# A change to a kernel

A Trainium2 kernel in Tile. Each change is traced through the code before it is run; then its result is given, and at the end why.

## The inputs

From the reference program:

~~~python
kernel_name = 'mk_recurrent_d1_jaxref_r4_6f8e87'
~~~

The reference program's inputs, by name, type and shape:

~~~text
L0_attn_x: float32 [4, 512, 512]
L0_attn_w_qkv: float32 [512, 1536]
L0_attn_w_out: float32 [512, 512]
L0_attn_q_gamma: float32 [32]
L0_attn_k_gamma: float32 [32]
L0_ffn_wq_gate: int32 [1408, 512]
L0_ffn_s_gate: float32 [1408]
L0_ffn_wq_up: int32 [1408, 512]
L0_ffn_s_up: float32 [1408]
L0_ffn_wq_down: int32 [512, 1408]
L0_ffn_s_down: float32 [512]
~~~

## The kernel

This version passes the check below. Parts that the changes do not touch are left out, as marked.

~~~python
from contextlib import ExitStack
import numpy as np
import concourse.bass as bass
import concourse.tile as tile
from concourse import mybir
from concourse.bass import ts
from concourse.masks import make_identity
from concourse._compat import with_exitstack
F32 = mybir.dt.float32
F32R = mybir.dt.float32r
BF16 = mybir.dt.bfloat16
U32 = mybir.dt.uint32
I32 = mybir.dt.int32
AF = mybir.ActivationFunctionType
ALU = mybir.AluOpType
AX = mybir.AxisListType
PSUM = bass.MemoryType.PSUM
P = 128
B, N, D = 4, 512, 512
NH, HD = 16, 32
HID = 1408
NT = N // P
NC = D // P
NF = HID // P
HPG = P // HD
LN_EPS = 1e-5
RMS_EPS = 1e-6
THETA = 10000.0
ZERO_POINT = 128.0
BIG = 1e30
EXACT_MAX = 256.0 - ZERO_POINT
def rope_table():
    exponent = np.arange(0, HD, 2, dtype=np.float32) / np.float32(HD)
    inv_freq = np.float32(1.0) / np.float32(THETA) ** exponent
    freqs = np.arange(N, dtype=np.float32)[:, None] * inv_freq[None, :]
    emb = np.concatenate((freqs, freqs), axis=-1)
    sign = np.where(np.arange(HD) < HD // 2, -1.0, 1.0).astype(np.float32)
    k = np.stack((np.cos(emb), np.sin(emb) * sign), axis=1)
    q = k * np.float32(-1.0 / np.sqrt(HD))
    return np.ascontiguousarray(np.stack((q, k), axis=1).astype(np.float32))
@with_exitstack
def interleaved(
    ctx: ExitStack,
    tc: tile.TileContext,
    x: bass.AP,
# ... lines 46 to 57 left out
    wide: bass.AP,
):
    nc = tc.nc
    xf = x.rearrange("b t d -> (b t) d")
    of = out.rearrange("b t d -> (b t) d")
    const = ctx.enter_context(tc.tile_pool(name="const", bufs=1))
    seq = ctx.enter_context(tc.tile_pool(name="seq", bufs=1))
    two = ctx.enter_context(tc.tile_pool(name="two", bufs=2))
    xp = ctx.enter_context(tc.tile_pool(name="xp", bufs=NT))
    pp = ctx.enter_context(tc.tile_pool(name="pp", bufs=6))
    ptp = ctx.enter_context(tc.tile_pool(name="ptp", bufs=4))
    qp = ctx.enter_context(tc.tile_pool(name="qp", bufs=NT))
    tp_ = ctx.enter_context(tc.tile_pool(name="tmp", bufs=3))
    wk = ctx.enter_context(tc.tile_pool(name="wk", bufs=3))
    small = ctx.enter_context(tc.tile_pool(name="small", bufs=4))
    ps_a = ctx.enter_context(tc.tile_pool(name="ps_a", bufs=4, space=PSUM))
    ps_t = ctx.enter_context(tc.tile_pool(name="ps_t", bufs=2, space=PSUM))
    ps_v = ctx.enter_context(tc.tile_pool(name="ps_v", bufs=1, space=PSUM))
    ps_d = ctx.enter_context(tc.tile_pool(name="ps_d", bufs=1, space=PSUM))
    ctx.enter_context(tc.manual_schedule())
    def work(name):
        return wk.tile([P, N], F32, tag="wk", name=name)
    def bank_a(name):
        return ps_a.tile([P, 512], F32, tag="a", name=name)
    def bank_t(name):
        return ps_t.tile([P, 512], F32, tag="t", name=name)
    def heads(a):
        return a.rearrange("p (h d) -> p h d", d=HD)
    def copy(scalar, dst, src):
        if scalar:
            nc.scalar.copy(dst, src)
        else:
            nc.vector.tensor_copy(dst, src)
    x_tiles = {}
    def load_x(b, t):
        xt = xp.tile([P, D], F32, tag="x", name=f"x_{b}_{t}")
        nc.sync.dma_start(xt, xf[ts(b * NT + t, P), :])
        x_tiles[b, t] = xt
    half = HD // 2
    first = NF - 3 * (NC - 1)
    chunks = [list(range(first))] + [list(range(first + 3 * g, first + 3 * g + 3)) for g in range(NC - 1)]
    FC = 3
    ident = const.tile([P, P], F32, name="ident")
# ... lines 101 to 103 left out
    gam = work("gam")[:, 0 : 4 * HD].rearrange("p (a c d) -> p a c d", a=2, c=2)
    for i, g in enumerate((q_gamma, k_gamma)):
        nc.scalar.dma_start(gam[:, i, 0, :], g.partition_broadcast(P))
    tab = const.tile([P, NT, 2, 2, HD], F32, name="tab")
    nc.scalar.dma_start(tab, rope.rearrange("(t p) a c d -> p t a c d", p=P))
    wqkv = const.tile([P, NC, 3, NC, P], F32, name="wqkv")
    def load_wqkv(groups):
        for c in range(NC):
            nc.sync.dma_start(
                wqkv[:, c, :, groups, :],
                w_qkv[ts(c, P), :].rearrange("p (i g d) -> p i g d", i=3, g=NC)[:, :, groups, :],
            )
    load_wqkv(slice(0, 1))
    mask = const.tile([P, N], F32, name="mask")
    nc.gpsimd.memset(mask, 0.0)
# ... lines 119 to 127 left out
    wout = const.tile([P, NC, D], F32, name="wout")
    oT = seq.tile([P, NC, N], F32, name="oT")
    wgT = const.tile([P, NC, HID], F32R, name="wgT")
    wuT = const.tile([P, NC, HID], F32R, name="wuT")
    wdT = const.tile([P, NF, D], F32R, name="wdT")
    scales = const.tile([P, 2 * NF], F32, name="scales")
    def load_scales():
        srow = work("srow")
        at = 0
        for s in (s_gate, s_up):
            n = s.shape[0] // P
            nc.sync.dma_start(srow[at : at + n, 0:P], s.rearrange("(c p) -> c p", p=P))
            at += n
        return srow, at
    sdown = const.tile([P, D], F32, name="sdown")
    def prepare_scales(srow, at):
        tp = bank_t("sps")
        nc.tensor.transpose(tp[:, 0:at], srow[0:at, 0:P], ident[0:at, 0:at])
        nc.vector.tensor_copy(scales, tp[:, 0:at])
    def prepare_table():
        for lo, hi in ((0, half), (half, 0)):
            nc.vector.tensor_copy(gam[:, :, 1, lo : lo + half], gam[:, :, 0, hi : hi + half])
        tab_f = tab.rearrange("p t a c d -> p t (a c d)")
        gam_f = gam.rearrange("p a c d -> p (a c d)")
        nc.vector.tensor_tensor(
            tab_f, tab_f, gam_f.unsqueeze(1).to_broadcast([P, NT, 4 * HD]), ALU.mult
        )
# ... lines 155 to 172 left out
    largest = const.tile([P, n_prep], F32, name="largest")
    loaded, turning, finished = [], [], set()
    rooms = [pp.tile([P, N], F32, tag="pr", name=f"room_{i}") for i in range(NC)]
    rooms += [wout[:, i, :] for i in range(NC)] + [oT[:, g, :] for g in range(1, NC)]
    now = [0]
    def load_weights(n):
        for _ in range(n):
            if todo and rooms:
                src, k, dst, name = todo.pop(0)
                room = rooms.pop(0)
                raw = room[:, : k * P]
                nc.sync.dma_start(raw.bitcast(U32), src.bitcast(U32))
                loaded.append((now[0], room, raw, k, dst, name))
    def turn_weights():
        _, room, raw, k, dst, name = loaded.pop(0)
        halves_ = raw.bitcast(BF16)
        n = k * P
        nc.scalar.copy(halves_[:, :n], raw.bitcast(U32))
        turned = halves_[:, n:].rearrange("p (c r) -> p c r", r=P)
        nc.sync.dma_start(turned, halves_[:, :n], transpose=True)
        turning.append((now[0], room, turned, k, dst, name))
    def finish_weights():
        _, room, turned, k, dst, name = turning.pop(0)
        i = len(finished)
        nc.vector.tensor_scalar(
            dst,
            turned,
            -ZERO_POINT,
            None,
            ALU.add,
            ALU.max,
            accum_out=largest[:, i : i + 1],
        )
        if len(finished) >= NC:
            rooms.append(room)
        finished.add(name)
    def weights(n=2):
        now[0] += 1
        for _ in range(n):
            if turning and now[0] - turning[0][0] >= 2:
                finish_weights()
        load_weights(n)
        for _ in range(n):
            if loaded and now[0] - loaded[0][0] >= 1:
                turn_weights()
    def find_wide():
        assert len(finished) == n_prep
        row = small.tile([P, 1], F32, tag="row", name="largest_row")
        nc.vector.tensor_reduce(row, largest, AX.X, ALU.max)
        tp = bank_t("largest_t")
        nc.tensor.transpose(tp[0:1, 0:P], row, ident)
        nc.vector.tensor_reduce(row[0:1, :], tp[0:1, 0:P], AX.X, ALU.max)
        nc.vector.tensor_single_scalar(wide, row[0:1, :], EXACT_MAX, ALU.is_ge)
    units = [(b, g) for b in range(B) for g in range(NC)]
    qT = seq.tile([P, N], F32, name="qT")
    kT = seq.tile([P, N], F32, name="kT")
    xnT = seq.tile([P, NC, N], F32, name="xnT")
    xh = seq.tile([P, NC, N], F32R, name="xh")
    xl = seq.tile([P, NC, N], F32R, name="xl")
    acc = seq.tile([P, NT, D], F32, name="acc")
    h = seq.tile([P, FC, 2, N], F32R, name="h")
    minus_half = const.tile([P, 2 * HPG], F32, name="minus_half")
    nc.gpsimd.memset(minus_half, -0.5)
    def inverse_root(dst, a, eps):
        nc.gpsimd.tensor_scalar_add(dst, a, eps)
        nc.gpsimd.tensor_tensor(dst, dst, minus_half[:, : dst.shape[-1]], ALU.pow)
    class Norm:
        def __init__(self, b):
            self.b = b
            self.mv = small.tile([P, NT, 2], F32, tag="mv", name=f"mv_{b}")
            self.rstd = small.tile([P, NT], F32, tag="ln_rstd", name=f"ln_rstd_{b}")
        def stats(self, t):
            st = small.tile([P, nc.vector.BN_STATS_DIM], F32, tag="st", name=f"st_{self.b}_{t}")
            nc.vector.bn_stats(st, x_tiles[self.b, t])
            nc.vector.bn_aggr(self.mv[:, t, :], st)
        def roots(self, ts_):
            inverse_root(self.rstd[:, ts_], self.mv[:, ts_, 1], LN_EPS)
        def apply(self, t):
            xt = x_tiles[self.b, t]
            nc.vector.tensor_scalar(
                xt, xt, self.mv[:, t, 0:1], self.rstd[:, t : t + 1], ALU.subtract, ALU.mult
            )
        def turn(self, t):
            tp = bank_t(f"xnt_{self.b}_{t}")
            for c in range(NC):
                nc.tensor.transpose(tp[:, ts(c, P)], x_tiles[self.b, t][:, ts(c, P)], ident)
            nc.scalar.copy(xnT[:, :, ts(t, P)], tp.rearrange("p (c r) -> p c r", r=P))
        def cut(self, t):
            cols = ts(t, P)
            nc.scalar.copy(xh[:, :, cols], xnT[:, :, cols])
            nc.gpsimd.tensor_tensor(
                xl[:, :, cols], xnT[:, :, cols], xh[:, :, cols].bitcast(F32), ALU.subtract
            )
    class Projection:
        def __init__(self, b, g):
            self.b, self.g = b, g
            self.v = two.tile([P, NT, P], F32, tag="v", name=f"v_{b}_{g}")
            self.banks, self.qk = {}, {}
        def product(self, t):
            bank = bank_a(f"qkv_{self.b}_{self.g}_{t}")[:, : 3 * P]
            for c in range(NC):
                nc.tensor.matmul(
                    bank.rearrange("p (i d) -> p i d", i=3),
                    lhsT=xnT[:, c, ts(t, P)],
                    rhs=wqkv[:, c, :, self.g, :],
                    start=(c == 0),
                    stop=(c == NC - 1),
                )
            self.banks[t] = bank
        def rotate(self, t):
            bank = self.banks[t]
            name = f"{self.b}_{self.g}_{t}"
            sq = tp_.tile([P, 2 * P], F32, tag="tmp", name=f"sq_{name}")
            nc.scalar.activation(sq, bank[:, : 2 * P], AF.Square)
            nc.scalar.copy(self.v[:, t, :], bank[:, 2 * P :])
            qk = qp.tile([P, 2 * P], F32, tag="qk", name=f"qk_{name}")
            qs = tp_.tile([P, 2 * P], F32, tag="tmp", name=f"qs_{name}")
            def four(a):
                return a.rearrange("p (i h d) -> p i h d", i=2, d=HD)
            def table(k, cols):
                a = tab[:, t, :, k, cols]
                return a.unsqueeze(2).to_broadcast([P, 2, HPG, a.shape[-1]])
            bank4 = four(bank[:, : 2 * P])
            nc.vector.tensor_tensor(four(qk), bank4, table(0, slice(0, HD)), ALU.mult)
            for lo, hi in ((0, half), (half, 0)):
                lo, hi = slice(lo, lo + half), slice(hi, hi + half)
                nc.vector.tensor_tensor(
                    four(qs)[:, :, :, lo], bank4[:, :, :, hi], table(1, lo), ALU.mult
                )
            ss = small.tile([P, 2 * HPG], F32, tag="ss", name=f"ss_{name}")
            nc.vector.tensor_reduce(ss, heads(sq), AX.X, ALU.add)
            nc.gpsimd.tensor_tensor(qk, qk, qs, ALU.add)
            inverse_root(ss, ss, HD * RMS_EPS)
            nc.gpsimd.tensor_tensor(
                heads(qk), heads(qk), ss.unsqueeze(2).to_broadcast([P, 2 * HPG, HD]), ALU.mult
            )
            self.qk[t] = qk
        def turn(self):
            for i, dst in enumerate((qT, kT)):
                tp = bank_t(f"qkt{i}_{self.b}_{self.g}")
                for t in range(NT):
                    nc.tensor.transpose(tp[:, ts(t, P)], self.qk[t][:, ts(i, P)], ident)
                copy(i == 0, dst, tp)
    class Step:
        def __init__(self, b, g, t, v, sums, pv):
            self.b, self.g, self.t, self.v, self.sums, self.pv = b, g, t, v, sums, pv
            self.keys = (t + 1) * P
            self.id = f"{b}_{g}_{t}"
            self.per = min(HPG, N // self.keys)
            self.rooms, self.probs, self.turned = [], [], []
        def scores(self, banks=None, at=0):
            self.banks = []
            self.whole = banks or [bank_a(f"sc_{self.id}_{j}") for j in range(HPG)]
            for j in range(HPG):
                bank = self.whole[j][:, at : at + self.keys]
                rows = slice(j * HD, (j + 1) * HD)
                nc.tensor.matmul(
                    bank,
                    lhsT=qT[rows, ts(self.t, P)],
                    rhs=kT[rows, : self.keys],
                    start=True,
                    stop=True,
                )
                self.banks.append(bank)
            self.least = small.tile([P, HPG], F32, tag="least", name=f"least_{self.id}")
        def probabilities(self, *js):
            for j in js:
                i = j % self.per
                if i == 0:
                    self.rooms.append(pp.tile([P, N], F32, tag="pr", name=f"pr_{self.id}_{j}"))
                pr = self.rooms[-1][:, i * self.keys : (i + 1) * self.keys]
                least = self.least[:, j : j + 1]
                nc.vector.tensor_tensor_reduce(
                    out=pr,
                    in0=self.banks[j],
                    in1=mask[:, N - self.keys :],
                    scale=float(HD),
                    scalar=3.0e38,
                    op0=ALU.add,
                    op1=ALU.min,
                    accum_out=least,
                )
                nc.scalar.activation(
                    pr,
                    pr,
                    AF.Exp,
                    bias=least,
                    scale=-1.0,
                    accum_out=self.sums[:, self.t, j : j + 1],
                )
                self.probs.append(pr)
        def turn(self, n, scalar):
            tp = bank_t(f"pt_{self.id}_{n}")
            pT = ptp.tile([P, N], F32, tag="pT", name=f"pT_{self.id}_{n}")
            for i in range(self.per):
                for k in range(self.t + 1):
                    nc.tensor.transpose(
                        tp[:, ts(i * (self.t + 1) + k, P)],
                        self.probs[n * self.per + i][:, ts(k, P)],
                        ident,
                    )
            used = self.per * self.keys
            copy(scalar, pT[:, :used], tp[:, :used])
            self.turned += [pT[:, i * self.keys : (i + 1) * self.keys] for i in range(self.per)]
        def values(self):
            for k in range(self.t + 1):
                for j in range(HPG):
                    nc.tensor.matmul(
                        self.pv[j * HD : (j + 1) * HD, ts(self.t, P)],
                        lhsT=self.v[:, k, ts(j, HD)],
                        rhs=self.turned[j][:, ts(k, P)],
                        start=(k == 0),
                        stop=(k == self.t),
                    )
        def spread_sums(self, tiles=range(NT)):
            n, cols = len(tiles), slice(tiles[0] * P, (tiles[-1] + 1) * P)
            if tiles[0] == 0:
                self.spread, self.rT = work(f"spread_{self.id}"), work(f"rT_{self.id}")
            sums = self.sums[:, tiles[0] : tiles[0] + n, :]
            nc.vector.reciprocal(sums, sums)
            nc.gpsimd.tensor_copy(
                heads(self.spread[:, cols]),
                sums.rearrange("p t j -> p (t j)").unsqueeze(2).to_broadcast([P, n * HPG, HD]),
            )
        def turn_sums(self, tiles=range(NT)):
            cols = slice(tiles[0] * P, (tiles[-1] + 1) * P)
            tp = bank_t(f"rt_{self.id}_{tiles[0]}")
            for t in tiles:
                nc.tensor.transpose(tp[:, ts(t, P)], self.spread[:, ts(t, P)], ident)
            nc.scalar.copy(self.rT[:, cols], tp[:, cols])
        def divide(self, tiles=range(NT)):
            cols = slice(tiles[0] * P, (tiles[-1] + 1) * P)
            nc.vector.tensor_tensor(
                oT[:, self.g, cols], self.pv[:, cols], self.rT[:, cols], ALU.mult
            )
    def steps(b, g, v):
        sums = small.tile([P, NT, HPG], F32, tag="sums", name=f"sums_{b}_{g}")
        pv = ps_v.tile([P, N], F32, tag="pv", name=f"pv_{b}_{g}")
        return [Step(b, g, t, v, sums, pv) for t in range(NT)]
    def hidden(b, f, i):
        assert "gu"[i] + f"_{f}" in finished
        bank = bank_a(f"h{i}_{b}_{f}")
        w = (wgT, wuT)[i]
        for a in (xh, xl):
            for c in range(NC):
                nc.tensor.matmul(
                    bank,
                    lhsT=w[:, c, ts(f, P)],
                    rhs=a[:, c, :],
                    start=(c == 0 and a is xh),
                    stop=(c == NC - 1 and a is xl),
                )
        return bank
    def gate(b, f, bank):
        sil = work(f"sil_{b}_{f}")
        nc.scalar.activation(sil, bank, AF.Silu, scale=scales[:, f : f + 1])
        return sil
    def gated(sil, f, bank, to):
        up = scales[:, NF + f : NF + f + 1]
        nc.vector.scalar_tensor_tensor(sil, bank, up, sil, ALU.mult, ALU.mult)
        nc.scalar.copy(to[:, 0, :], sil)
        nc.gpsimd.tensor_tensor(to[:, 1, :], sil, to[:, 0, :].bitcast(F32), ALU.subtract)
    def contract(b, g, t, other=False):
        name = f"dn_{b}_{g}_{t}"
        bank = bank_t(name) if other else ps_d.tile([P, D], F32, tag="dn", name=name)
        fs = chunks[g]
        assert all(f"d_{m}_{f - f % 4}" in finished for m in range(NC) for f in fs)
        for i, f in enumerate(fs):
            for a in range(2):
                nc.tensor.matmul(
                    bank,
                    lhsT=h[:, i, a, ts(t, P)],
                    rhs=wdT[:, f, :],
                    start=(i == 0 and a == 0),
                    stop=(f == fs[-1] and a == 1),
                )
        def add():
            at = acc[:, t, :]
            if g == 0:
                nc.vector.tensor_copy(at, bank)
            else:
                nc.vector.tensor_tensor(at, bank, at, ALU.add)
            if (b, g) == units[-1]:
                nc.gpsimd.tensor_tensor(at, at, sdown, ALU.mult)
        return add
    class Result:
        def __init__(self, b):
            self.b, self.gates, self.banks, self.x = b, [], {}, {}
        def gate(self, t):
            at = acc[:, t, :]
            if self.b < B - 1:
                nc.vector.tensor_tensor(at, at, sdown, ALU.mult)
            o = xp.tile([P, D], F32, tag="x", name=f"o_{self.b}_{t}")
            nc.scalar.activation(o, at, AF.Silu)
            self.gates.append(o)
        def load(self, t):
            self.x[t] = xnT[:, t, :] if self.b == B - 1 else work(f"xr_{self.b}_{t}")
            nc.sync.dma_start(self.x[t], xf[ts(self.b * NT + t, P), :])
        def project(self, t, groups=range(NC)):
            if groups[0] == 0:
                self.banks[t] = bank_a(f"so_{self.b}_{t}")
            for g in groups:
                nc.tensor.matmul(
                    self.banks[t],
                    lhsT=oT[:, g, ts(t, P)],
                    rhs=wout[:, g, :],
                    start=(g == 0),
                    stop=(g == NC - 1),
                )
        def store(self, t, cut=False):
            o = self.gates[t]
            for i, cols in enumerate((slice(0, D // 2), slice(D // 2, D)) if cut else (slice(0, D),)):
                a = o[:, cols]
                nc.vector.tensor_tensor(a, self.banks[t][:, cols], a, ALU.mult)
                engine = nc.vector if cut else nc.gpsimd
                engine.tensor_tensor(a, a, self.x[t][:, cols], ALU.add)
                queue = nc.scalar if i else nc.sync
                queue.dma_start(of[ts(self.b * NT + t, P), cols], a)
    def hidden_window(b, g, last, fresh, result, norm, beside):
        if result is not None:
            result.gate(0)
        def drain(i):
            if last is not None:
                last.turn(i, scalar=False)
                last.turn(i + 1, scalar=True)
        def turned(*tiles):
            if norm is not None:
                for t in tiles:
                    norm.turn(t)
        fills = [
            lambda: drain(0),
            lambda: drain(2),
            lambda: (last.spread_sums() if last is not None else None, fresh.turn()),
            lambda: turned(0, 1),
            lambda: turned(2),
            lambda: turned(3),
        ]
        for i, f in enumerate(chunks[g]):
            bank = hidden(b, f, 0)
            sil = gate(b, f, bank)
            if fills:
                fills.pop(0)()
            if result is not None:
                result.gate(2 * i + 1)
            bank = hidden(b, f, 1)
            gated(sil, f, bank, h[:, i])
            if fills:
                fills.pop(0)()
            if result is not None and i == 0:
                result.gate(2)
            for e in beside[i]:
                e()
            if b == 0:
                weights()
        if last is not None:
            last.turn_sums()
            last.values()
    def attention_window(b, g, last, s, fresh, norm, result):
        def halves(*tiles):
            if norm is not None:
                for t in tiles:
                    norm.cut(t)
        def project(t):
            fresh.product(t)
        def rotate(t):
            fresh.rotate(t)
        def beside(t):
            if b == 0:
                weights()
            if result is not None:
                result.project(t)
                result.store(t)
        s[0].scores()
        s[1].scores(s[0].whole, s[0].keys)
        s[0].probabilities(0, 1, 2, 3)
        add = contract(b, g, 0)
        s[1].probabilities(0)
        add()
        s[1].probabilities(1, 2, 3)
        if last is not None:
            last.divide()
        add = contract(b, g, 1, other=True)
        halves(0, 1)
        s[0].turn(0, scalar=False)
        project(0)
        add()
        rotate(0)
        beside(0)
        add = contract(b, g, 2)
        s[0].values()
        s[2].scores()
        add()
        s[2].probabilities(0, 1, 2, 3)
        s[1].turn(0, scalar=True)
        s[1].turn(1, scalar=False)
        project(1)
        rotate(1)
        halves(2, 3)
        beside(1)
        add = contract(b, g, 3)
        s[1].values()
        s[3].scores()
        add()
        s[3].probabilities(0, 1)
        s[2].turn(0, scalar=True)
        s[3].probabilities(2)
        s[2].turn(1, scalar=False)
        s[3].probabilities(3)
        project(2)
        s[2].turn(2, scalar=True)
        s[2].turn(3, scalar=False)
        rotate(2)
        beside(2)
        project(3)
        s[2].values()
        rotate(3)
        beside(3)
    def last_window(b, g, last, s, result):
        s[0].scores()
        s[0].probabilities(0, 1, 2, 3)
        add = contract(b, g, 0)
        s[1].scores()
        add()
        s[1].probabilities(0, 1, 2, 3)
        last.divide()
        add = contract(b, g, 1)
        s[0].turn(0, scalar=False)
        s[2].scores()
        s[2].probabilities(0)
        add()
        s[2].probabilities(1, 2, 3)
        s[0].values()
        add = contract(b, g, 2)
        s[1].turn(0, scalar=False)
        s[1].turn(1, scalar=False)
        s[3].scores()
        s[3].probabilities(0)
        add()
        s[3].probabilities(1)
        s[1].values()
        add = contract(b, g, 3)
        s[2].turn(0, scalar=False)
        s[3].probabilities(2)
        s[2].turn(1, scalar=False)
        s[3].probabilities(3)
        add()
        first, fourth = range(NT - 1), range(NT - 1, NT)
        s[3].spread_sums(first)
        s[3].spread_sums(fourth)
        for t in range(NT):
            result.gate(t)
        result.project(0, range(NC - 1))
        s[2].turn(2, scalar=False)
        s[2].turn(3, scalar=False)
        result.project(1, range(NC - 1))
        s[3].turn_sums(first)
        s[2].values()
        s[3].turn(0, scalar=False)
        s[3].divide(first)
        result.project(2, range(NC - 1))
        s[3].turn(1, scalar=False)
        result.project(3, range(NC - 1))
        s[3].turn(2, scalar=True)
        result.project(0, range(NC - 1, NC))
        s[3].turn(3, scalar=False)
        result.store(0)
        s[3].turn_sums(fourth)
        result.project(1, range(NC - 1, NC))
        result.store(1)
        s[3].values()
        s[3].divide(fourth)
        result.project(2, range(NC - 1, NC))
        result.store(2)
        result.project(NT - 1, range(NC - 1, NC))
        result.store(NT - 1, cut=True)
    def prologue():
        norm, fresh = Norm(0), Projection(0, 0)
        load_weights(4)
        scales_in = load_scales()
        load_weights(4)
        for t in range(NT):
            norm.stats(t)
            norm.roots(slice(t, t + 1))
            if t:
                norm.apply(t - 1)
                norm.turn(t - 1)
        norm.apply(NT - 1)
        norm.turn(NT - 1)
        prepare_table()
        for t in range(NT):
            norm.cut(t)
        for _ in range(4):
            turn_weights()
        fresh.product(0)
        fresh.rotate(0)
        for _ in range(4):
            turn_weights()
        for t in range(1, NT):
            fresh.product(t)
            fresh.rotate(t)
            if t > 1:
                finish_weights()
                finish_weights()
        load_wqkv(slice(1, NC))
        nc.sync.dma_start(sdown, s_down.partition_broadcast(P))
        load_weights(3)
        now[0] += 1
        prepare_scales(*scales_in)
        return fresh
    fresh, last, norm = prologue(), None, None
    for u, (b, g) in enumerate(units):
        result = Result(b - 1) if g == 0 and b else None
        beside = [[], [], []]
        if g == NC - 2 and b + 1 < B:
            for t in range(NT):
                load_x(b + 1, t)
            norm = Norm(b + 1)
            beside[1] += [lambda t=t: norm.stats(t) for t in (0, 1)]
            beside[2] += [lambda t=t: norm.stats(t) for t in (2, 3)]
            beside[2].append(lambda: norm.roots(slice(0, NT)))
        if g == NC - 1 and b + 1 < B:
            for i, tiles in enumerate(((0, 1), (2, 3))):
                beside[i] += [lambda t=t: norm.apply(t) for t in tiles]
        due = norm if g == NC - 1 and b + 1 < B else None
        hidden_window(b, g, last, fresh, result, due, beside)
        if result is not None:
            for t in range(NT):
                result.load(t)
        if (b, g) == (0, NC - 1):
            nc.sync.dma_start(wout, w_out.rearrange("(c p) m -> p c m", p=P))
        if (b, g) == (0, NC - 2):
            find_wide()
        s = steps(b, g, fresh.v)
        if u + 1 == len(units):
            break
        fresh = Projection(*units[u + 1])
        attention_window(b, g, last, s, fresh, due, result)
        last = s[3]
    result = Result(B - 1)
    for t in range(NT):
        result.load(t)
    last_window(b, g, last, s, result)
@with_exitstack
def in_float32(
    ctx: ExitStack,
    tc: tile.TileContext,
    x: bass.AP,
    w_qkv: bass.AP,
# ... lines 721 to 731 left out
):
    nc = tc.nc
    xf = x.rearrange("b t d -> (b t) d")
    of = out.rearrange("b t d -> (b t) d")
    const = ctx.enter_context(tc.tile_pool(name="const", bufs=1))
    xp = ctx.enter_context(tc.tile_pool(name="xp", bufs=2 * NT))
    xtp = ctx.enter_context(tc.tile_pool(name="xtp", bufs=1))
    seq = ctx.enter_context(tc.tile_pool(name="seq", bufs=4))
    pp = ctx.enter_context(tc.tile_pool(name="pp", bufs=6))
    ptp = ctx.enter_context(tc.tile_pool(name="ptp", bufs=6))
    wk = ctx.enter_context(tc.tile_pool(name="wk", bufs=8))
    small = ctx.enter_context(tc.tile_pool(name="small", bufs=4))
    ps_acc = ctx.enter_context(tc.tile_pool(name="ps_acc", bufs=4, space=PSUM))
    ps_mm = ctx.enter_context(tc.tile_pool(name="ps_mm", bufs=3, space=PSUM))
    ps_pv = ctx.enter_context(tc.tile_pool(name="ps_pv", bufs=1, space=PSUM))
    def work(name, dtype=F32):
        return wk.tile([P, N], dtype, tag="wk", name=name)
    def mm_bank(name):
        return ps_mm.tile([P, 512], F32, tag="mm", name=name)
    def acc_bank(name):
        return ps_acc.tile([P, 512], F32, tag="acc", name=name)
    copies = [0]
    def evacuate(dst, src):
        copies[0] += 1
        if copies[0] % 2:
            nc.vector.tensor_copy(dst, src)
        else:
            nc.scalar.copy(dst, src)
    def load_x(b):
        tiles = []
        for t in range(NT):
            xt = xp.tile([P, D], F32, tag="x", name=f"x_{b}_{t}")
            nc.sync.dma_start(xt, xf[ts(b * NT + t, P), :])
            tiles.append(xt)
        return tiles
    ident = const.tile([P, P], F32, name="ident")
    make_identity(nc, ident)
    x_next = load_x(0)
    wqkv = const.tile([P, NC, 3 * D], F32, name="wqkv")
    for c in range(NC):
        nc.sync.dma_start(wqkv[:, c, :], w_qkv[ts(c, P), :])
    mask = const.tile([P, N], F32, name="mask")
    nc.gpsimd.memset(mask, 0.0)
# ... lines 775 to 783 left out
    gam = const.tile([P, 2, 2, HD], F32, name="gam")
    half = HD // 2
    for i, g in enumerate((q_gamma, k_gamma)):
        nc.sync.dma_start(gam[:, i, 0, :], g.partition_broadcast(P))
        nc.sync.dma_start(gam[:, i, 1, 0:half], g[half:HD].partition_broadcast(P))
        nc.sync.dma_start(gam[:, i, 1, half:HD], g[0:half].partition_broadcast(P))
    tab = const.tile([P, NT, 2, 2, HD], F32, name="tab")
    nc.sync.dma_start(tab, rope.rearrange("(t p) a c d -> p t a c d", p=P))
    tab_f = tab.rearrange("p t a c d -> p t (a c d)")
    gam_f = gam.rearrange("p a c d -> p (a c d)")
# ... lines 794 to 796 left out
    wout = const.tile([P, NC, D], F32, name="wout")
    nc.sync.dma_start(wout, w_out.rearrange("(c p) m -> p c m", p=P))
    scales = const.tile([P, 2 * NF + NC], F32, name="scales")
    srow = work("srow")
    at = 0
    for s in (s_gate, s_up, s_down):
        n = s.shape[0] // P
        nc.sync.dma_start(srow[at : at + n, 0:P], s.rearrange("(c p) -> c p", p=P))
        at += n
    sps = mm_bank("sps")
    nc.tensor.transpose(sps[:, 0:at], srow[0:at, 0:P], ident[0:at, 0:at])
    nc.vector.tensor_copy(scales, sps[:, 0:at])
    wgT = const.tile([P, NC, HID], F32, name="wgT")
    wuT = const.tile([P, NC, HID], F32, name="wuT")
    wdT = const.tile([P, NF, D], F32, name="wdT")
    def prepare(src, scale, n, dst, name):
        raw = work(f"raw_{name}", I32)
        nc.sync.dma_start(raw[:, : n * P], src)
        wf = work(f"wf_{name}")
        nc.vector.tensor_scalar(
            wf[:, : n * P], raw[:, : n * P], -ZERO_POINT, scale, ALU.add, ALU.mult
        )
        tp = mm_bank(f"wt_{name}")
        for c in range(n):
            nc.tensor.transpose(tp[:, ts(c, P)], wf[:, ts(c, P)], ident)
        tp3 = tp[:, : n * P].rearrange("p (c r) -> p c r", r=P)
        evacuate(dst, tp3)
    def preparations():
        for i, (src, dst) in enumerate(((wq_gate, wgT), (wq_up, wuT))):
            for f in range(NF):
                col = i * NF + f
# ... lines 828 to 840 left out
    def normalise(b, x_tiles):
        xnT = xtp.tile([P, NC, N], F32, tag="xnT", name=f"xnT_{b}")
        mv = small.tile([P, NT, 2], F32, tag="mv", name=f"mv_{b}")
        for t in range(NT):
            st = small.tile([P, nc.vector.BN_STATS_DIM], F32, tag="st", name=f"st_{b}_{t}")
            nc.vector.bn_stats(st, x_tiles[t])
            nc.vector.bn_aggr(mv[:, t, :], st)
        rstd = small.tile([P, NT], F32, tag="ln_rstd", name=f"ln_rstd_{b}")
# ... lines 849 to 851 left out
        for t in range(NT):
# ... lines 853 to 860 left out
            evacuate(xnT[:, :, ts(t, P)], tp3)
        return xnT
    def project_qkv(b, xnT):
        qT = seq.tile([P, NC, N], F32, tag="seq", name=f"qT_{b}")
        kT = seq.tile([P, NC, N], F32, tag="seq", name=f"kT_{b}")
        v = seq.tile([P, NT, D], F32, tag="seq", name=f"v_{b}")
        def rotated(t):
            banks = []
            for i in range(3):
                bank = acc_bank(f"qk_{b}_{t}_{i}") if i < 2 else mm_bank(f"v_{b}_{t}")
                for c in range(NC):
                    nc.tensor.matmul(
# ... lines 873 to 877 left out
                    )
                banks.append(bank)
            nc.scalar.copy(v[:, t, :], banks[2])
            ss = small.tile([P, 2, NH], F32, tag="ss", name=f"ss_{b}_{t}")
# ... lines 882 to 891 left out
            for i in range(2):
# ... lines 893 to 914 left out
                nc.gpsimd.tensor_tensor(qc, qc, qs, ALU.add)
                res.append(qc)
            return res
        def turn(t, pair):
            for i, dst in enumerate((qT, kT)):
                tp = mm_bank(f"qkt_{b}_{t}_{i}")
                for g in range(NC):
                    nc.tensor.transpose(tp[:, ts(g, P)], pair[i][:, ts(g, P)], ident)
                evacuate(dst[:, :, ts(t, P)], tp.rearrange("p (g r) -> p g r", r=P))
        before = None
        for t in range(NT):
            pair = rotated(t)
            if before is not None:
                turn(*before)
            before = (t, pair)
        turn(*before)
        return qT, kT, v
    def attention(b, qT, kT, v, between):
        oT = seq.tile([P, NC, N], F32, tag="seq", name=f"oT_{b}")
        sums, pvs = {}, {}
        def scores(g, t):
            if t == 0:
                sums[g] = small.tile([P, NT, HPG], F32, tag="sums", name=f"sums_{b}_{g}")
            keys = (t + 1) * P
            banks = []
            for j in range(HPG):
                bank = acc_bank(f"sc_{b}_{g}_{t}_{j}")
                rows = slice(j * HD, (j + 1) * HD)
                nc.tensor.matmul(
                    bank[:, :keys],
                    lhsT=qT[rows, g, ts(t, P)],
                    rhs=kT[rows, g, :keys],
                    start=True,
                    stop=True,
                )
                banks.append(bank)
            least = small.tile([P, HPG], F32, tag="least", name=f"least_{b}_{g}_{t}")
            probs = []
            for j in range(HPG):
                pr = pp.tile([P, N], F32, tag="pr", name=f"pr_{b}_{g}_{t}_{j}")
                nc.vector.tensor_tensor_reduce(
                    out=pr[:, :keys],
                    in0=banks[j][:, :keys],
                    in1=mask[:, N - keys :],
                    scale=1.0,
                    scalar=3.0e38,
                    op0=ALU.add,
                    op1=ALU.min,
                    accum_out=least[:, j : j + 1],
                )
                nc.scalar.activation(
                    pr[:, :keys],
                    pr[:, :keys],
                    AF.Exp,
                    bias=least[:, j : j + 1],
                    scale=-1.0,
                    accum_out=sums[g][:, t, j : j + 1],
                )
                probs.append(pr)
            return probs
        def values(g, t, probs):
            if t == 0:
                pvs[g] = ps_pv.tile([P, N], F32, tag="pv", name=f"pv_{b}_{g}")
            keys = (t + 1) * P
            turned = []
            for j in range(HPG):
                tp = mm_bank(f"pt_{b}_{g}_{t}_{j}")
                for k in range(t + 1):
                    nc.tensor.transpose(tp[:, ts(k, P)], probs[j][:, ts(k, P)], ident)
                pT = ptp.tile([P, N], F32, tag="pT", name=f"pT_{b}_{g}_{t}_{j}")
                evacuate(pT[:, :keys], tp[:, :keys])
                turned.append(pT)
            for k in range(t + 1):
                for j in range(HPG):
                    head = g * HPG + j
                    nc.tensor.matmul(
                        pvs[g][j * HD : (j + 1) * HD, ts(t, P)],
                        lhsT=v[:, k, ts(head, HD)],
                        rhs=turned[j][:, ts(k, P)],
                        start=(k == 0),
                        stop=(k == t),
                    )
            if t == NT - 1:
                finish(g)
        def finish(g):
            nc.vector.reciprocal(sums[g], sums[g])
            spread = work(f"spread_{b}_{g}")
            nc.gpsimd.tensor_copy(
                spread.rearrange("p (s d) -> p s d", d=HD),
                sums[g].rearrange("p t j -> p (t j)").unsqueeze(2).to_broadcast([P, NT * HPG, HD]),
            )
            tp = mm_bank(f"rt_{b}_{g}")
            for t in range(NT):
                nc.tensor.transpose(tp[:, ts(t, P)], spread[:, ts(t, P)], ident)
            rT = work(f"rT_{b}_{g}")
            nc.scalar.copy(rT, tp)
            nc.vector.tensor_tensor(oT[:, g, :], pvs[g], rT, ALU.mult)
        before = None
# ... lines 1013 to 1021 left out
    def project_out(b, oT):
        s = seq.tile([P, NT, D], F32, tag="seq", name=f"s_{b}")
# ... lines 1024 to 1035 left out
    def ffn(b, xnT, s, x_tiles):
        down = [acc_bank(f"dn_{b}_{t}") for t in range(NT)]
        def hidden(f):
# ... lines 1039 to 1053 left out
            return h
        def contract(f, h):
            for t in range(NT):
                nc.tensor.matmul(
                    down[t],
                    lhsT=h[:, ts(t, P)],
                    rhs=wdT[:, f, :],
                    start=(f == 0),
                    stop=(f == NF - 1),
                )
        before = None
# ... lines 1065 to 1082 left out
        def between():
            for _ in range(3):
                if todo:
                    prepare(*todo.pop(0))
# ... lines 1087 to 1089 left out
def attn_times_ffn(tc: tile.TileContext, *args: bass.AP):
    nc = tc.nc
    with tc.tile_pool(name="flag", bufs=1) as flag:
        wide = flag.tile([1, 1], I32, name="wide")
        interleaved(tc, *args, wide=wide)
        over = nc.values_load(wide, min_val=0, max_val=1)
        with tc.If(over != 0):
            in_float32(tc, *args)
_INS = [
# ... lines 1099 to 1110 left out
def kernel(**inputs):
# ... lines 1112 to 1117 left out
    for name, a in given.items():
        arrays[f"in_{name}"] = a
        args.append(
            nc.dram_tensor(f"in_{name}", a.shape, mybir.dt.from_np(a.dtype), kind="ExternalInput").ap()
        )
    args.append(nc.dram_tensor("out_0", (B, N, D), F32, kind="ExternalOutput").ap())
# ... lines 1124 to 1128 left out
~~~

## The check

Each version is built for the chip and then run in the instruction-level simulator with its race detector on. The run must end, and the outputs must be finite and agree with the reference within bounds. A version can fail by a data race, a semaphore race, a deadlock, NaN or inf, wrong values, a read of memory that it has not written, or a refusal by the build. The simulator fills memory that was never written with NaN and refuses most reads of bytes that still belong to an earlier tile. Tile gives a tile its slot at its first write; tiles of one tag take their slots in the order in which the code first writes them, while other ready work may be reordered; a deadlock over slots is found when the kernel is built. The race detector takes semaphore waits and drains, with what follows from them, as order. Queue order serves between TensorE's matmuls and transposes, except in the row-tile case below; on another engine it does not order a compute instruction's write after an earlier compute instruction's read, whatever the distance. It also counts as data races, when nothing orders them, two engines on one PSUM bank and 32-partition quadrant, reads included; two matmuls from different row tiles of one tiling mode into one bank and quadrant; and two Pool instructions in which different Q7 cores both read or both write the same 16 partitions, the cores being counted from each operand's start partition. A wait on an engine's compute instruction covers its earlier compute instructions. Most reads of SBUF or PSUM bytes last written under another tensor's name are refused, padding included.

## Change 1, to the kernel above

~~~diff
--- before.py
+++ after.py
@@ -64,8 +64,8 @@
     seq = ctx.enter_context(tc.tile_pool(name="seq", bufs=1))
     two = ctx.enter_context(tc.tile_pool(name="two", bufs=2))
     xp = ctx.enter_context(tc.tile_pool(name="xp", bufs=NT))
-    pp = ctx.enter_context(tc.tile_pool(name="pp", bufs=6))
-    ptp = ctx.enter_context(tc.tile_pool(name="ptp", bufs=4))
+    pp = ctx.enter_context(tc.tile_pool(name="pp", bufs=8))
+    ptp = ctx.enter_context(tc.tile_pool(name="ptp", bufs=2))
     qp = ctx.enter_context(tc.tile_pool(name="qp", bufs=NT))
     tp_ = ctx.enter_context(tc.tile_pool(name="tmp", bufs=3))
     wk = ctx.enter_context(tc.tile_pool(name="wk", bufs=3))
@@ -268,8 +268,8 @@
             self.b, self.g = b, g
             self.v = two.tile([P, NT, P], F32, tag="v", name=f"v_{b}_{g}")
             self.banks, self.qk = {}, {}
-        def product(self, t):
-            bank = bank_a(f"qkv_{self.b}_{self.g}_{t}")[:, : 3 * P]
+        def product(self, t, other=False):
+            bank = (bank_t if other else bank_a)(f"qkv_{self.b}_{self.g}_{t}")[:, : 3 * P]
             for c in range(NC):
                 nc.tensor.matmul(
                     bank.rearrange("p (i d) -> p i d", i=3),
@@ -320,6 +320,7 @@
             self.id = f"{b}_{g}_{t}"
             self.per = min(HPG, N // self.keys)
             self.rooms, self.probs, self.turned = [], [], []
+            self.before = None
         def scores(self, banks=None, at=0):
             self.banks = []
             self.whole = banks or [bank_a(f"sc_{self.id}_{j}") for j in range(HPG)]
@@ -363,7 +364,8 @@
                 self.probs.append(pr)
         def turn(self, n, scalar):
             tp = bank_t(f"pt_{self.id}_{n}")
-            pT = ptp.tile([P, N], F32, tag="pT", name=f"pT_{self.id}_{n}")
+            pool, tag = (ptp, "pT") if n < 2 else (pp, "pr")
+            pT = pool.tile([P, N], F32, tag=tag, name=f"pT_{self.id}_{n}")
             for i in range(self.per):
                 for k in range(self.t + 1):
                     nc.tensor.transpose(
@@ -373,14 +375,34 @@
                     )
             used = self.per * self.keys
             copy(scalar, pT[:, :used], tp[:, :used])
-            self.turned += [pT[:, i * self.keys : (i + 1) * self.keys] for i in range(self.per)]
+            self.turned += [
+                pT[:, i * self.keys : (i + 1) * self.keys].rearrange("p (k q) -> p k q", q=P)
+                for i in range(self.per)
+            ]
+        def swap(self, *ns):
+            used = self.per * self.keys
+            blocks = used // P
+            for n in ns:
+                room = self.rooms[n]
+                turned = ptp.tile([P, N], F32, tag="pT", name=f"tw_{self.id}_{n}")
+                nc.vector.transpose(
+                    turned[:, :used].rearrange("p (c b k) -> p c b k", c=4, b=blocks),
+                    room[:, :used].rearrange("p (b k c) -> p c b k", c=4, b=blocks),
+                )
+                for r in range(4):
+                    nc.sync.dma_start(
+                        room[:, r * used // 4 : (r + 1) * used // 4], turned[ts(r, 32), :used]
+                    )
+                view = room[:, :used].rearrange("p (r b q) -> p b r q", r=4, b=blocks)
+                for i in range(self.per):
+                    self.turned.append(view[:, i * (self.t + 1) : (i + 1) * (self.t + 1)])
         def values(self):
             for k in range(self.t + 1):
                 for j in range(HPG):
                     nc.tensor.matmul(
                         self.pv[j * HD : (j + 1) * HD, ts(self.t, P)],
                         lhsT=self.v[:, k, ts(j, HD)],
-                        rhs=self.turned[j][:, ts(k, P)],
+                        rhs=self.turned[j][:, k],
                         start=(k == 0),
                         stop=(k == self.t),
                     )
@@ -479,20 +501,25 @@
                     start=(g == 0),
                     stop=(g == NC - 1),
                 )
-        def store(self, t, cut=False):
+        def finish(self, t, cut=False):
             o = self.gates[t]
-            for i, cols in enumerate((slice(0, D // 2), slice(D // 2, D)) if cut else (slice(0, D),)):
+            for cols in (slice(0, D // 2), slice(D // 2, D)) if cut else (slice(0, D),):
                 a = o[:, cols]
                 nc.vector.tensor_tensor(a, self.banks[t][:, cols], a, ALU.mult)
                 engine = nc.vector if cut else nc.gpsimd
                 engine.tensor_tensor(a, a, self.x[t][:, cols], ALU.add)
+        def store(self, t, cut=False):
+            o = self.gates[t]
+            for i, cols in enumerate((slice(0, D // 2), slice(D // 2, D)) if cut else (slice(0, D),)):
                 queue = nc.scalar if i else nc.sync
-                queue.dma_start(of[ts(self.b * NT + t, P), cols], a)
+                queue.dma_start(of[ts(self.b * NT + t, P), cols], o[:, cols])
+    def swapped(b):
+        return b > 0
     def hidden_window(b, g, last, fresh, result, norm, beside):
         if result is not None:
             result.gate(0)
         def drain(i):
-            if last is not None:
+            if last is not None and not swapped(last.b):
                 last.turn(i, scalar=False)
                 last.turn(i + 1, scalar=True)
         def turned(*tiles):
@@ -526,8 +553,10 @@
                 weights()
         if last is not None:
             last.turn_sums()
+            if swapped(last.b):
+                last.before.values()
             last.values()
-    def attention_window(b, g, last, s, fresh, norm, result):
+    def attention_window(b, g, last, s, fresh, norm):
         def halves(*tiles):
             if norm is not None:
                 for t in tiles:
@@ -539,9 +568,6 @@
         def beside(t):
             if b == 0:
                 weights()
-            if result is not None:
-                result.project(t)
-                result.store(t)
         s[0].scores()
         s[1].scores(s[0].whole, s[0].keys)
         s[0].probabilities(0, 1, 2, 3)
@@ -587,6 +613,69 @@
         s[2].values()
         rotate(3)
         beside(3)
+    def swapped_window(b, g, last, s, fresh, norm, result):
+        def halves(*tiles):
+            if norm is not None:
+                for t in tiles:
+                    norm.cut(t)
+        def project(t):
+            fresh.product(t, other=True)
+        def beside(t):
+            if result is not None:
+                result.project(t)
+                result.finish(t)
+        def load(*tiles):
+            if result is not None:
+                for t in tiles:
+                    result.load(t)
+        load(0)
+        s[0].scores()
+        s[1].scores(s[0].whole, s[0].keys)
+        s[0].probabilities(0, 1, 2, 3)
+        add = contract(b, g, 0)
+        s[1].probabilities(0)
+        add()
+        s[1].probabilities(1, 2)
+        s[0].swap(0)
+        s[1].probabilities(3)
+        last.divide()
+        add = contract(b, g, 1, other=True)
+        halves(0, 1)
+        s[1].swap(0)
+        project(0)
+        add()
+        s[1].swap(1)
+        load(1, 2)
+        fresh.rotate(0)
+        beside(0)
+        s[2].scores()
+        s[2].probabilities(0, 1, 2, 3)
+        project(1)
+        s[2].swap(0, 1)
+        load(3)
+        fresh.rotate(1)
+        halves(2, 3)
+        beside(1)
+        add = contract(b, g, 2)
+        s[2].swap(2, 3)
+        add()
+        add = contract(b, g, 3)
+        s[0].values()
+        s[1].values()
+        s[3].scores()
+        add()
+        s[3].probabilities(0, 1, 2, 3)
+        project(2)
+        s[3].swap(0, 1)
+        fresh.rotate(2)
+        beside(2)
+        project(3)
+        s[3].swap(2, 3)
+        fresh.rotate(3)
+        beside(3)
+        if result is not None:
+            for t in range(NT):
+                result.store(t)
     def last_window(b, g, last, s, result):
         s[0].scores()
         s[0].probabilities(0, 1, 2, 3)
@@ -635,15 +724,19 @@
         s[3].turn(2, scalar=True)
         result.project(0, range(NC - 1, NC))
         s[3].turn(3, scalar=False)
+        result.finish(0)
         result.store(0)
         s[3].turn_sums(fourth)
         result.project(1, range(NC - 1, NC))
+        result.finish(1)
         result.store(1)
         s[3].values()
         s[3].divide(fourth)
         result.project(2, range(NC - 1, NC))
+        result.finish(2)
         result.store(2)
         result.project(NT - 1, range(NC - 1, NC))
+        result.finish(NT - 1, cut=True)
         result.store(NT - 1, cut=True)
     def prologue():
         norm, fresh = Norm(0), Projection(0, 0)
@@ -695,9 +788,6 @@
                 beside[i] += [lambda t=t: norm.apply(t) for t in tiles]
         due = norm if g == NC - 1 and b + 1 < B else None
         hidden_window(b, g, last, fresh, result, due, beside)
-        if result is not None:
-            for t in range(NT):
-                result.load(t)
         if (b, g) == (0, NC - 1):
             nc.sync.dma_start(wout, w_out.rearrange("(c p) m -> p c m", p=P))
         if (b, g) == (0, NC - 2):
@@ -706,8 +796,12 @@
         if u + 1 == len(units):
             break
         fresh = Projection(*units[u + 1])
-        attention_window(b, g, last, s, fresh, due, result)
+        if swapped(b):
+            swapped_window(b, g, last, s, fresh, due, result)
+        else:
+            attention_window(b, g, last, s, fresh, due)
         last = s[3]
+        last.before = s[2]
     result = Result(B - 1)
     for t in range(NT):
         result.load(t)
~~~

### Trace

1. The hunks, in order.
- Pools: `pp` (tag `pr`) goes from 6 to 8 buffers, `ptp` (tag `pT`) from 4 to 2.
- `product(other)`: the bank may come from `bank_t`.
- `Step.before` is a Python field.
- `Step.turn`: n of 2 or 3 takes a `pr` slot; `turned` entries become `[P, k, 128]` views.
- `swap`: a Vector transpose into a `pT` tile, four sync DMAs back into the room, and a permuted view.
- `values`: rhs is `self.turned[j][:, k]`.
- `store` splits into `finish` and `store`; `swapped(b)` is b > 0.
- `hidden_window`: no drain for swapped steps, and `last.before.values()` is added.
- `attention_window` loses `result`; `swapped_window` is new.
- `last_window` calls `finish` before `store`; the main loop drops its four loads and selects the window.

2. Space. Both pools hold `[P, N]` F32 tiles of 2048 bytes per partition. Before: 6 + 4 = 10 tiles. After: 8 + 2 = 10. PSUM stays at 4 + 2 + 1 + 1 = 8 banks. No growth.

3. Does the Vector transpose plus the DMA give keys on partitions? The input view is `p (b k c) -> p c b k`, with c = 4 and k = 32. In a 32-partition group r, row i holds query 32r+i, and element (c,b,k) is key 4k+c of block b. The 32×32 transpose swaps i and k, so `turned[32r+k, c*used/4 + 32b + i]` is query 32r+i, key 4k+c. The Trainium skill's VectorE page gives this engine a transpose of independent 32×32 blocks landing in SBUF, which is what is needed. The input has three free dims with steps 1, 128 and 4, within a 4-D operand.

4. The DMA reads `turned[ts(r, 32), :used]`, 32 rows of `used`, and writes `[128, used/4]`. In flat order, source (k, c, 32b+i) is k·used + c·used/4 + rest, which is destination row 4k+c. Row 4k+c then holds key 4k+c, with column r·used/4 + 32b + i. For used = 512 a row is 128 columns, with 4 blocks of 32; for t = 2 it is 96 columns, with 3 blocks. Both agree with `p (r b q) -> p b r q`. Each side steps partitions in dim 0 only, so the partition trap of the DMA rules is not met. The two shapes differ ([128,128] against [32,512]) at equal element count. Whether the builder accepts that is not shown by any printed line; this stays a risk.

5. Head indexing. s[0]: per = 4, blocks = 4, head i takes block i. s[1]: per = 2, head i takes blocks 2i and 2i+1; `swap(0)` then `swap(1)` append heads 0,1 then 2,3. s[2] and s[3]: per = 1, four swaps in order 0..3. `turned[j][:, k]` is [P,4,32], 128 queries in order r, q. The output is `pv[32 rows, 128]`, two-dimensional. Counts match; dimensions do not. `product` reshapes its bank to three dims beside a three-dim rhs, so equality might be wanted by the builder. Nothing printed demands it, hence a second risk of the same kind.

6. Does each swap follow all its writes? s[0].swap(0) follows all four s[0] probabilities. s[1].swap(0) follows `s[1].probabilities(3)`. `s[2].swap(0, 1)` and `swap(2, 3)` follow all four s[2] heads, and s[3]'s follow its four. Only `:used` columns are read, all written under the same room name. The room is rewritten by DMA after the transpose read it, a dependency Tile sees through both tiles. The four DMAs write disjoint columns. `values` then waits on all of them.

7. `pr` slots in `swapped_window`. s[0] takes 1, s[1] takes 2, s[2] takes 4: 7 live. s[3] needs 4. One is free, and three come back from `s[0].values()` and `s[1].values()`, both written before `s[3].probabilities`. At the end s[2] and s[3] hold 8. The next hidden window runs `last.before.values()` and `last.values()` before the next s[0] room. The count reaches 8 exactly, without a cycle.

8. `pr` and `pT` slots in `attention_window`, b = 0. s[1].turn uses two `pT` after `s[0].values()`; s[2].turn(0), (1) come after `s[1].values()`. At `s[2].turn(3)` the live `pr` are at most room 3 of s[2], four of s[3] and pT 2 and 3: 7. In the hidden window `last.turn(0)` and `(1)` follow `s[2].values()`. The prologue's four pp rooms never return to `rooms`, since only `len(finished) >= NC` appends. In `last_window`, s[3].turn(0) follows `s[2].values()`, and `pr` holds at most 7 during s[2].turn(3). Swap's own `pT` tiles free after their four DMAs. No stall remains.

9. PSUM in the swapped window. bank_t order: dn_1, qkv_0, qkv_1, qkv_2, qkv_3. `project(0)` takes the second bank while dn_1 is open; `add()` and `rotate(0)` free both before `project(1)`. bank_a: s[0] and s[1] share four; so_0 follows s[1]'s last read and is consumed by `finish(0)` before `s[2].scores()`. so_1 follows s[2]'s heads and so_2 follows s[3]'s. ps_d: dn_0, dn_2 and dn_3 each get their `add()` before the next. This works with one bank.

10. `pv` and flags. Step s[0] of unit u first writes `pv_u` after `last.divide()`, which frees the single bank. Values for s[2] and s[3] now run in the next hidden window, before turn_sums' product is used in `divide`. In a quadrant j, groups t = 0..3 open and close one at a time, so a first matmul clears only bits of finished groups. Row tiles are the same (K = 128).

11. Does v survive the deferral? Tag `v` has 2 buffers. `last` and `last.before` read v of u-1 in hidden window u; v of u+1 is first written in window u by `rotate`. Two live at most. `sums` is taken in `spread_sums` of the next hidden window, after all four s[3] heads.

12. Residual loads, tag `wk`, 3 buffers. At `load(0)`, rT is live until `last.divide()` and spread's readers precede, so a slot is available. At `load(1, 2)`, x0, x1 and x2 are live and rT has been released by the earlier divide. `load(3)` follows `finish(0)` inside `beside(0)`. `result` exists only for u = 4, 8, 12, all swapped, so dropping it from `attention_window` loses nothing.

13. Moved stores. `finish` leaves o ready; `store` sends `o[:, cols]` after it. The xp slots are next wanted by `load_x` at g = 2, two units later, or, after u = 12, by the gates of `last_window`. The final unit's cut halves are both finished, then sent on sync and scalar. oT[:, 3] is written by `last.divide()` before `beside(0)` projects; oT[:, 0] is overwritten only in the following unit.

14. Transition at u = 4: last.b = 0, so `drain` still turns s[3], and `before` is unused. At u = 5 last.b = 1 and `before` is s[2] of u = 4. At u = 15 it is swapped too. Crossbar transposes come from the weight preparation in the prologue and b == 0, and swap's DMAs are plain; no second transposing stream appears.

15. Weighing. Slots, banks, index maps and release order close. The riskiest new access is the DMA from `turned[ts(r, 32), :used]` into the 128-row room, closed for values by row 4k+c. What stays open is acceptance by the build of that unequal shape and of the 3-D rhs against a 2-D output. Neither is a shown rule. The forecast is that it passes, with a refusal by the build the main alternative.

Verdict before the run: it passes the check (chance of passing: 73 in 100).

### Result

The version passed the check. It also gave the right result on a Trainium2 chip.

## Why change 1 passed

A near version deadlocked:

~~~text
DeadlockException: Deadlock detected!
Tile pT_0_0_2_2_616 (needed by I-620, InstTensorCopy from kernel.py::89) is waiting for a slot of tag 'pT' of pool 'ptp' (bufs=2); all of that tag's slots are held by pT_0_0_2_0_593, pT_0_0_2_1_602.
If the tiles on a line above must be live at the same time, raise bufs= for their tag or give some of them another tag.
  line 1149, in kernel: with tile.TileContext(nc) as tc:
~~~

From that version to this one (the hunks that bear on the fault; 9 others are left out):

~~~diff
--- before.py
+++ after.py
@@ -65,6 +65,5 @@
     two = ctx.enter_context(tc.tile_pool(name="two", bufs=2))
     xp = ctx.enter_context(tc.tile_pool(name="xp", bufs=NT))
-    pp = ctx.enter_context(tc.tile_pool(name="pp", bufs=6))
-    tw = ctx.enter_context(tc.tile_pool(name="tw", bufs=2))
+    pp = ctx.enter_context(tc.tile_pool(name="pp", bufs=8))
     ptp = ctx.enter_context(tc.tile_pool(name="ptp", bufs=2))
     qp = ctx.enter_context(tc.tile_pool(name="qp", bufs=NT))
@@ -365,5 +365,6 @@
         def turn(self, n, scalar):
             tp = bank_t(f"pt_{self.id}_{n}")
-            pT = ptp.tile([P, N], F32, tag="pT", name=f"pT_{self.id}_{n}")
+            pool, tag = (ptp, "pT") if n < 2 else (pp, "pr")
+            pT = pool.tile([P, N], F32, tag=tag, name=f"pT_{self.id}_{n}")
             for i in range(self.per):
                 for k in range(self.t + 1):
@@ -613,4 +614,67 @@
         rotate(3)
         beside(3)
+    def swapped_window(b, g, last, s, fresh, norm, result):
+        def halves(*tiles):
+            if norm is not None:
+                for t in tiles:
+                    norm.cut(t)
+        def project(t):
+            fresh.product(t, other=True)
+        def beside(t):
+            if result is not None:
+                result.project(t)
+                result.finish(t)
+        def load(*tiles):
+            if result is not None:
+                for t in tiles:
+                    result.load(t)
+        load(0)
+        s[0].scores()
+        s[1].scores(s[0].whole, s[0].keys)
+        s[0].probabilities(0, 1, 2, 3)
+        add = contract(b, g, 0)
+        s[1].probabilities(0)
+        add()
+        s[1].probabilities(1, 2)
+        s[0].swap(0)
+        s[1].probabilities(3)
+        last.divide()
+        add = contract(b, g, 1, other=True)
+        halves(0, 1)
+        s[1].swap(0)
+        project(0)
+        add()
+        s[1].swap(1)
+        load(1, 2)
+        fresh.rotate(0)
+        beside(0)
+        s[2].scores()
+        s[2].probabilities(0, 1, 2, 3)
+        project(1)
+        s[2].swap(0, 1)
+        load(3)
+        fresh.rotate(1)
+        halves(2, 3)
+        beside(1)
+        add = contract(b, g, 2)
+        s[2].swap(2, 3)
+        add()
+        add = contract(b, g, 3)
+        s[0].values()
+        s[1].values()
+        s[3].scores()
+        add()
+        s[3].probabilities(0, 1, 2, 3)
+        project(2)
+        s[3].swap(0, 1)
+        fresh.rotate(2)
+        beside(2)
+        project(3)
+        s[3].swap(2, 3)
+        fresh.rotate(3)
+        beside(3)
+        if result is not None:
+            for t in range(NT):
+                result.store(t)
     def last_window(b, g, last, s, result):
         s[0].scores()
~~~

The tightest place is slots of `pT` in `attention_window`, which units with b = 0 still use. `ptp` falls to `bufs=2`, yet step s[2] turns four heads before `s[2].values()`, the first reader that can release any of them. The line that keeps it sound is `pool, tag = (ptp, "pT") if n < 2 else (pp, "pr")`. Turned tiles 0 and 1 fill `pT`, and tiles 2 and 3 go to `pp`, now `bufs=8`.

The count there closes. At `s[2].turn(3, scalar=False)` the `pr` slots hold at most the fourth room of s[2], four rooms of s[3] and two turned tiles: 7 of 8.

The near version wrote `ptp.tile` for every n with the same two buffers. Its message reports `pT_0_0_2_2_616` waiting while `pT_0_0_2_0_593` and `pT_0_0_2_1_602` hold both slots. Those are the third, first and second turned heads of step 0_0_2, and `values()` stands after the fourth turn. The rule comes from the message: tiles live together need that many slots or another tag.

In `swapped_window` the peak is exactly 8. s[0], s[1] and s[2] hold 1 + 2 + 4, and s[3] takes its four only after `s[0].values()` and `s[1].values()` give back three.

The trace in hindsight. The forecast was right. Step 8 decided it: it counts `pr` with turned tiles 2 and 3 inside it and reaches 7, and it places each pair of `pT` tiles after the `values()` that frees the previous pair. Step 7 counts the other window to exactly 8. 

Step 15 named the swap DMA as the riskiest access, while the near run points to the slots that step 8 had closed. Steps 4 and 5 left open whether the build takes the unequal shapes of `room[:, r * used // 4 : (r + 1) * used // 4]` and `turned[ts(r, 32), :used]`, and the 3-D `self.turned[j][:, k]` beside a 2-D output. The result settles both: built, simulated and right on the chip.

To carry over. When a pool's `bufs` is cut, count the tiles of each tag written before the first reader that releases one, in every window that still uses it. Where some move to another tag, recount that tag's peak too.
